# A change to a kernel

A Trainium2 kernel in raw Bass. Each change is traced through the code before it is run; then its result is given, and at the end why.

## The inputs

The reference program's inputs, by name, type and shape:

~~~text
L0_attn_x: float32 [4, 256, 256]
L0_attn_Wq: float32 [128, 256]
L0_attn_Wk: float32 [128, 256]
L0_attn_Wv: float32 [256, 256]
L0_attn_Wog: float32 [256, 256]
L0_attn_Wig: float32 [8, 256]
L0_attn_big: float32 [8]
L0_attn_Wfg: float32 [8, 256]
L0_attn_bfg: float32 [8]
L0_attn_gamma: float32 [8, 32]
L0_attn_Wout: float32 [256, 256]
L0_ffn_router_w: float32 [16, 256]
L0_ffn_expert_bias: float32 [16]
L0_ffn_gate_proj: float32 [16, 256, 224]
L0_ffn_up_proj: float32 [16, 256, 224]
L0_ffn_down_proj: float32 [16, 224, 256]
L1_attn_Wq: float32 [128, 256]
L1_attn_Wk: float32 [128, 256]
L1_attn_Wkg1: float32 [16, 256]
L1_attn_Wkg2: float32 [128, 16]
L1_attn_bkg2: float32 [128]
L1_attn_Wv: float32 [256, 256]
L1_attn_Wg: float32 [256, 256]
L1_attn_bg: float32 [256]
L1_attn_Wo: float32 [256, 256]
L1_ffn_gate_weight: float32 [32, 256]
L1_ffn_gate_up_proj: float32 [32, 192, 256]
L1_ffn_down_proj: float32 [32, 256, 96]
L1_ffn_layer_alpha: float32 []
~~~

## The kernel

This version passes the check below. Parts that the changes do not touch are left out, as marked.

~~~python
import itertools
from contextlib import ExitStack
import concourse.bass as bass
from concourse import mybir
ALU = mybir.AluOpType
ACT = mybir.ActivationFunctionType
F32 = mybir.dt.float32
F32R = mybir.dt.float32r
BF16 = mybir.dt.bfloat16
U32 = mybir.dt.uint32
I32 = mybir.dt.int32
AX_X = mybir.AxisListType.X
P = 128
BANK = 512
def build_kernel(nc, a, out):
    B, S, D = a["x"].shape
    T = B * S
    NT = T // P
    KD = D // P
    TB = S // P
    HALF = NT // 2
# ... lines 22 to 34 left out
    E0, I0 = a["gateup0"].shape[0], a["gateup0"].shape[2] // 2
    PAIR, QUAD = 2, 4
    E1, I1 = a["gateup1"].shape[0] * QUAD, a["gateup1"].shape[2] // 2 // QUAD
# ... lines 38 to 41 left out
    with ExitStack() as ctx:
        def sb(name, shape, dt=F32):
            return ctx.enter_context(nc.sbuf_tensor(name, shape, dt))
        def sem(name):
            return ctx.enter_context(nc.semaphore(name))
        PS = ctx.enter_context(nc.psum_tensor("PS", [P, 8, BANK], F32))
        def bank(n):
            return PS[:, n, :]
        TOP0 = 4
        SLOT_TILES = (T * TOP0 - E0) // P + E0
        FEWEST = T * TOP0 // P
        TABLE = 48
        xg = nc.dram_tensor("xg", (E0 * T, D), F32).ap()
        yg = nc.dram_tensor("yg", (SLOT_TILES * P, D), F32).ap()
# ... lines 56 to 66 left out
        bg = sb("bg", [1, D])
        wkg2 = sb("wkg2", [16, P])
        iota_e = sb("iota_e", [P, E1])
        first8 = sb("first8", [P, 8])
        sums = sb("sums", [P, E0 + E1 + NH1])
        wr_sum = sums[:, 0:E0 + E1]
        head_sum = sums[:, E0 + E1:E0 + E1 + NH1]
        block2 = sb("block2", [P, 2, 2 * NH1])
        sel0 = sb("sel0", [P, B * NH0], F32R)
        rep1 = sb("rep1", [P, 8, P], F32R)
        earlier = sb("earlier", [P, P], BF16)
# ... lines 78 to 85 stand in the diff
        XL = sb("XL", [P, KD, T], F32R)
        HTH, HTL = XH, XL
        OGATE = sb("OGATE", [P, NT, D])
        HC = sb("HC", [P, NT, D])
        QT = sb("QT", [P, T])
        LT = QT[0:2 * (E0 + E1), :]
        VXC = NT * NH0 * (DV0 + 1)
        FA_WORDS = KD * T + KD * W0C + VXC + DV0 + 2 * T + KD * D + 2 * BANK
        SQ = sb("SQ", [P, 4, D])
        FA = sb("FA", [P, FA_WORDS])
        at = 0
        def take(n):
            nonlocal at
            at += n
            return FA[:, at - n:at]
# ... lines 101 to 113 left out
        OT = take(KD * T).rearrange("p (k t) -> p k t", k=KD)
        GLA_WORDS = at
        packed_at = FA[:, 0:NT * E0 * TOP0].rearrange("p (t e k) -> p t e k", t=NT, e=E0)
        packed_sum = FA[:, 512:512 + NT * TOP0]
        packed_off = FA[:, 576:576 + E0]
        passed = FA[0:1, 1024:1024 + TABLE * E0].rearrange("p (i e) -> p i e", i=TABLE)
# ... lines 120 to 129 stand in the diff
        MD = 2 * D
        SLOT = 2 * MG + 2 * MD
# ... lines 132 to 141 left out
        W1T = XB[:, :, :].rearrange("p t d -> p (t d)")[:, 0:KD * W1C].rearrange("p (k n) -> p k n", k=KD)
# ... lines 143 to 147 left out
        WRT = sb("WRT", [P, KD, E0 + E1])
        WRC = E0 + E1
        WRS = sb("WRS", [P, KD, 2 * WRC], F32R)
        GI = sb("GI", [P, S])
        GF = sb("GF", [P, S])
        slots_f = GI[:, 0:NT * TOP0]
        ranked = GF[:, 0:HALF * E0 * TOP0].rearrange("p (t e k) -> p t e k", t=HALF, e=E0)
        etiles, elast, efirst = [GI[:, NT * TOP0 + n * E0:NT * TOP0 + (n + 1) * E0] for n in range(3)]
# ... lines 156 to 177 left out
        LG = sb("LG", [P, NT, E1])
        PR = sb("PR", [P, NT, E1])
        picks = PR[:].rearrange("p t e -> p (t e)").bitcast(BF16).rearrange("p (t e k) -> p t e k", t=NT, e=E0)
        EQ = sb("EQ", [P, NT, E1])
        rsum = sb("rsum", [P, NT])
        rbest = sb("rbest", [P, NT])
        top = sb("top", [P, NT, 8])
        tix = sb("tix", [P, NT, 8], U32)
        slots, packed = [tix[:].rearrange("p t k -> p (t k)")[:, c:c + NT * TOP0] for c in (0, NT * TOP0)]
        tif = sb("tif", [P, NT, 8])
        t1 = sb("t1", [P, NT, 8])
# ... lines 189 to 194 stand in the diff
        SIL = sb("SIL", [P, 2, 256])
        WEIGHTS = [WW[:, 0, :], WW[:, 1, :], WW[:, 2, :], SIL[:].rearrange("p a c -> p (a c)")[:, 0:3 * P]]
# ... lines 197 to 242 left out
        dve_chain = sem("dve_chain")
# ... lines 244 to 268 left out
        x_act = sem("x_act")
# ... lines 270 to 272 left out
        rt_exp = sem("rt_exp")
        weights_ready = sem("weights_ready")
# ... lines 275 to 302 left out
        xg_zero = sem("xg_zero")
        mask_ready = sem("mask_ready")
# ... lines 305 to 311 stand in the diff
        gu_split = sem("gu_split")
        sx_tp = sem("sx_tp")
# ... lines 314 to 323 left out
        back_used = sem("back_used")
        stored_to = sem("stored_to")
        yg_zero = sem("yg_zero")
# ... lines 327 to 329 left out
            def link(self, ins):
                ins.then_inc(self.s, 1)
                self.n += 1
                self.eng.wait_ge(self.s, self.n)
# ... lines 334 to 341 left out
        def col(ap, n):
            return ap.unsqueeze(2).broadcast_to([P, ap.shape[1], n])
# ... lines 344 to 346 left out
        def wait_x(eng, n, t):
            before = (n - 1) * (NT // 2)
            if t // 2 % 2:
                eng.wait_ge(x_act, NT + before + 2 * (t // 4) + t % 2 + 1)
            else:
                eng.wait_ge(x_dve, before + 2 * (t // 4) + t % 2 + 1)
        class Moe:
            def __init__(self, n, E, I, pair, parts, chunks, top):
# ... lines 355 to 364 left out
            def part(self, u, j):
# ... lines 366 to 370 left out
            def buffers(self, par):
# ... lines 372 to 378 left out
                else:
                    g = [FA[:, 0:n], RA[:, 0:n], RA[:, n:2 * n]]
                    d = [FA[:, GLA_WORDS:GLA_WORDS + self.dcols], RA[:, 2 * n:2 * n + self.dcols],
                         flat(W1H)[:, 0:self.dcols]]
                return g + d
        MOES = [Moe(0, E0, I0, 1, 1, 2, 4), Moe(1, E1, I1, PAIR, QUAD // PAIR, 3, 8)]
# ... lines 385 to 411 left out
                        fn((pos - lag) % m.body, base + m.total + pos - lag)
        LN_BASE = (0, 2, 2 + NT // 2, 3 + NT // 2)
# ... lines 414 to 419 stand in the diff
        FOLD_COPY_AT, FOLD_AT = 4, 8
        SCALE_AT, SCALED_AT = 3 * NH0, 4 * NH0 - 2
# ... lines 422 to 424 left out
        def _(sp):
            sp.dma_start(XT, a["xT"].rearrange("(k p) t -> p k t", p=P)).then_inc(ld_xt, 16)
            sp.dma_start(W0T, a["w0T"].rearrange("(k p) n -> p k n", p=P)).then_inc(ld_w0, 16)
            consts = [(ident[:], a["ident"]), (identb[:], a["identb"]), (futb[:], a["futb"]),
                      (head_masks[:], a["head_masks"]), (gate_b[:], a["gate_b"]), (gamma[:], a["gamma"]),
                      (bias_r0[:], a["bias_r0"]), (alpha[:], a["alpha"]), (bkg[:], a["bkg"]), (bg[:], a["bg"]),
                      (wkg2[:], a["wkg2T"]), (iota_e[:], a["iota_e"]), (first8[:], a["first8"]),
# ... lines 432 to 439 left out
            def load_expert(m, e, par, free_at):
# ... lines 441 to 444 left out
                sp.dma_start(land_g.rearrange("p (k c) -> p k c", k=KD),
                             gate_up[bass.ds(e, 1)].rearrange("o (k p) i -> p (o k) i", p=P)
                             ).then_inc(ld_exp[par], 16)
                sp.dma_start(land_d.rearrange("p (c d) -> p c d", d=D),
                             src[bass.ds(e, 1)].rearrange("o (c p) d -> p (o c) d", p=m.IP)
# ... lines 450 to 463 left out
        def _(pool):
# ... lines 465 to 475 left out
            ch.link(pool.memset(round_mark[:], 0.0))
# ... lines 477 to 487 left out
            def split_expert(m, par, loaded, free_at, ordinal):
# ... lines 489 to 491 left out
                pool.tensor_tensor(round_mark[:, 0:1], round_mark[:, 1:2], round_mark[:, 2:3], ALU.add)
# ... lines 493 to 506 left out
            pool.tensor_tensor(round_mark[:, 0:1], round_mark[:, 1:2], round_mark[:, 2:3], ALU.add).then_inc(gu_split, 3)
            ch.n += 6
            for t in range(NT):
                pool.wait_ge(hc_ready, t + 1)
                pool.tensor_tensor(OGATE[:, t, :], OGATE[:, t, :], HC[:, t, :], ALU.mult).then_inc(og_ready, 1)
# ... lines 512 to 526 stand in the diff
                g, gh, gl, d, dh, dl = m.slot(e)
                pool.wait_ge(ld_exp[e % 2], loads * (e // 2 + 1))
                pool.wait_ge(sgu_done, free_at)
                pool.tensor_tensor(round_mark[:, 0:1], round_mark[:, 1:2], round_mark[:, 2:3], ALU.add)
# ... lines 531 to 534 left out
                pool.tensor_tensor(round_mark[:, 0:1], round_mark[:, 1:2], round_mark[:, 2:3], ALU.add)
                pool.tensor_scalar(dh, d, 1.0, 0.0, ALU.mult, ALU.add).then_inc(pool_chain, 1)
                pool.wait_ge(pool_chain, chained + 2 * e + 2)
# ... lines 538 to 558 stand in the diff
            pool.wait_ge(q_ready, 4)
            g, gh, gl, d, dh, dl = m.buffers(0)
            done = chained + 2 * EB[1]
# ... lines 562 to 579 left out
            pool.wait_ge(weights_ready, 2)
# ... lines 581 to 586 left out
        def _(act):
# ... lines 588 to 601 left out
            act.dma_start(xg.rearrange("(n p) d -> p n d", p=P),
                          EQ[:].rearrange("p t e -> p (t e)").unsqueeze(1).broadcast_to([P, E0 * NT, D])
                          ).then_inc(xg_zero, 16)
            ch.link(act.activation(GF[:], bank(1)[:, 0:S], ACT.Tanh, bias=gate_bs[:, 1:2], scale=1.0 / CAP))
            ch.link(act.activation(GF[:], GF[:], ACT.Exp, scale=-CAP))
# ... lines 607 to 611 left out
            for t in range(NT):
                act.wait_ge(vo_mm, t + 1)
                act.activation(VX[:, t, :, 0:DV0], bank(6 + t % 2)[:, 0:D].rearrange("p (h v) -> p h v", h=NH0), ACT.Copy)
                act.activation(OGATE[:, t, :], bank(6 + t % 2)[:, D:2 * D], ACT.Sigmoid).then_inc(vo_done, 1)
            act.wait_ge(nl_ready, 1)
            act.activation(NL[:], NL[:], ACT.Exp).then_inc(floor_ready, 1)
# ... lines 618 to 627 left out
            def half_x(f):
                for t in range(f * HALF, (f + 1) * HALF):
                    act.wait_ge(lg_ready, t + 1)
                    act.activation(XB[:, t, :], y_bank(t)[:, 0:D], ACT.Identity, bias=nb[:, t:t + 1],
                                   scale=rstd[:, t:t + 1]).then_inc(x_act, 1)
            def half_rstd(f):
                tiles = slice(f * HALF, (f + 1) * HALF)
                act.wait_ge(ln_var, f + 1)
                act.activation(rstd[:, tiles], rv[:, tiles], ACT.Sqrt).then_inc(ln_rstd, 1)
            for u in range((B + 1) * NH0):
                b, h = u // NH0, u % NH0
                if b < B:
                    act.wait_ge(r_ready, u + 1)
                    if u >= 2:
                        act.wait_ge(w_ready, u - 1)
                    c = 32 * b + HEAD_ORDER[h]
# ... lines 644 to 649 stand in the diff
                if b >= 1 and h == EVAC_AT:
                    act.wait_ge(av_done, b * NH0)
# ... lines 652 to 654 left out
                    if b == B:
                        for p in range(HALF // 2):
                            turned_hi(p)
                        warm(ACT.Sqrt)
                if b >= 1 and h in SQUARE_AT:
                    square((b - 1) * TB + SQUARE_AT.index(h))
            def head_rstd(n, nh, tiles=slice(0, NT)):
# ... lines 662 to 664 left out
                act.activation(hr[:, tiles, 0:nh], hr[:, tiles, 0:nh], ACT.Sqrt).then_inc(rstd_ready, 1)
# ... lines 666 to 670 left out
            def layernorm(n, dst):
# ... lines 672 to 675 left out
                for t in range(NT):
                    if t // 2 % 2:
                        act.activation(dst[:, t, :], bank(4 + t // 2)[:, (t % 2) * D:(t % 2 + 1) * D], ACT.Identity,
                                       bias=nb[:, t:t + 1], scale=rstd[:, t:t + 1]).then_inc(x_act, 1)
                warm(ACT.Exp)
# ... lines 681 to 683 left out
            def router_exp(n, E):
                act.wait_ge(rt_max, n + 1)
                act.activation(PR[:, :, 0:E], LG[:, :, 0:E], ACT.Exp).then_inc(rt_exp, 1)
                warm(ACT.Silu)
            def moe_act(m):
                IP, I = m.IP, m.I
                def silu(pos, u, j):
                    s, q = (pos * m.parts + j) % 2, m.part(u, j)
# ... lines 692 to 700 left out
            room = xg.rearrange("(n p) d -> n p d", p=P)
            rows = {}
            row_regs = [act.alloc_register(f"row{j}") for j in range(ROWS_AT_ONCE)]
            def load_tile(i):
                if i % ROWS_AT_ONCE == 0:
# ... lines 706 to 716 stand in the diff
                I, IP, IC, N = MOES[0].I, MOES[0].IP, MOES[0].IC, SLOT_TILES
                def tokens_hi(i):
                    act.wait_ge(sx_tp, i + 1)
# ... lines 720 to 730 stand in the diff
                for i in range(N + 3):
                    if i + 1 < N:
# ... lines 733 to 751 left out
                    if 0 <= i - 2 < N:
                        v = i - 2
                        act.wait_ge(tiles_done, v + 1)
                        if v >= 4:
                            act.wait_ge(yg_st[v % 4], 16 * (v // 4))
                        act.activation(YO[:, v % 4, :], bank(6 + v % 2)[:, 0:D], ACT.Copy).then_inc(y_evac, 1)
            def layernorm_pairs(dst, hi):
                warm(ACT.Sqrt)
                for p in range(NT // 2):
# ... lines 761 to 763 left out
                    if p % 2:
                        act.wait_ge(ln_bias, LN_BASE[1] + p + 1)
                        for t in (2 * p, 2 * p + 1):
                            act.activation(dst[:, t, :], XB[:, t, :], ACT.Identity, bias=nb[:, t:t + 1],
                                           scale=rstd[:, t:t + 1]).then_inc(x_act, 1)
# ... lines 769 to 772 left out
            head_rstd(0, NH0, slice(HALF, NT))
# ... lines 774 to 776 left out
            for p in range(HALF // 2, NT // 2):
                turned_hi(p)
            half_rstd(1)
# ... lines 780 to 786 stand in the diff
            for hf in range(2):
                act.wait_ge(g_mm, hf + 1)
# ... lines 789 to 795 left out
            for hf in range(2):
                act.wait_ge(kg_abs, hf + 1)
                exps = ch.mark(act.activation(KGL[:, halves[hf]], KGL[:, halves[hf]], ACT.Exp, scale=-1.0))
# ... lines 799 to 804 left out
            for hf in range(2):
                act.wait_ge(kg_log_sigmoid, hf + 1)
                act.activation(DEC[:, halves[hf]], KG[:, halves[hf]], ACT.Exp, scale=1.0 / GATE_NORM
# ... lines 808 to 812 left out
            for p in range(NT // 2):
                act.wait_ge(og_mm, p + 1)
                act.activation(OGATE[:, 2 * p:2 * p + 2, :], bank(6 + p % 2).rearrange("p (t d) -> p t d", t=2),
# ... lines 816 to 823 left out
            layernorm(2, XB)
            hi_parts(3, XH)
            evacuate_logits()
            router_exp(1, E1)
# ... lines 828 to 830 left out
        def _(dve):
            ch = Counter(dve, dve_chain)
            dve.memset(zb[:], 0.0).then_inc(zb_set, 1)
            dve.memset(EQ[:], 0.0).then_inc(zero_set, 1)
# ... lines 835 to 901 left out
            def head_var(n, nh, eps, src, tiles=slice(0, NT)):
                ch.link(dve.tensor_scalar(hs[:, tiles, 0:nh], src, nh / D, eps, ALU.mult, ALU.add))
                dve.reciprocal(hr[:, tiles, 0:nh], hs[:, tiles, 0:nh]).then_inc(var_ready, 1)
            early, early_rest = hs[:, 0:HALF, 0:NH0], hs[:, 0:HALF, NH0:2 * NH0]
            early_scale, early_square = hr[:, 0:HALF, 0:NH0], hr[:, 0:HALF, NH0:2 * NH0]
            def early_guess():
                dve.wait_ge(sq_read, HALF)
# ... lines 909 to 931 left out
            def half_tiles(f):
                return range(f * HALF, (f + 1) * HALF)
# ... lines 934 to 936 left out
            def half_var(f, stats):
                tiles = slice(f * HALF, (f + 1) * HALF)
                ch.need(stats)
                for t in half_tiles(f):
                    ins = dve.bn_aggr(mv[:, t, :], st[:, t, :])
                ch.link(ins)
                ch.link(dve.tensor_scalar(rv[:, tiles], mv[:, tiles, 1], EPS_LN, None, ALU.add))
                dve.reciprocal(rv[:, tiles], rv[:, tiles]).then_inc(ln_var, 1)
            def half_logits(f):
                tiles = slice(f * HALF, (f + 1) * HALF)
                dve.wait_ge(ln_rstd, f + 1)
                dve.scalar_tensor_tensor(out=nb[:, tiles], in0=mv[:, tiles, 0], scalar=-1.0, in1=rstd[:, tiles],
                                         op0=ALU.mult, op1=ALU.mult).then_inc(ln_bias, 1)
                dve.wait_ge(ln_bias, f + 1)
                for t in half_tiles(f):
                    ins = dve.scalar_tensor_tensor(out=LG[:, t, E0:2 * E0], in0=wr0_sum, scalar=nb[:, t:t + 1],
                                                   in1=bias_r0[:], op0=ALU.mult, op1=ALU.add)
                ch.link(ins)
                for t in half_tiles(f):
                    dve.scalar_tensor_tensor(out=LG[:, t, 0:E0], in0=y_bank(t)[:, D:DR], scalar=rstd[:, t:t + 1],
                                             in1=LG[:, t, E0:2 * E0], op0=ALU.mult, op1=ALU.add).then_inc(lg_ready, 1)
            def half_picks(f):
                tiles = slice(f * HALF, (f + 1) * HALF)
                for t in half_tiles(f):
                    dve.wait_ge(lg_ready, t + 1)
                    ins = dve.max(top[:, t, :], LG[:, t, 0:E0])
                ch.link(ins)
# ... lines 964 to 973 stand in the diff
            def half_slots(f):
                n, shape = HALF * TOP0, [P, HALF, E0, TOP0]
                dve.wait_ge(rank_mm, f + 1)
                ranks = bank(2 + f)[:, 0:HALF * E0].rearrange("p (t e) -> p t e", t=HALF)
                ch.link(dve.tensor_tensor(ranked, picks[:, f * HALF:(f + 1) * HALF], ranks.unsqueeze(3).broadcast_to(shape),
                                          ALU.mult))
                ch.link(dve.tensor_reduce(slots_f[:, f * n:(f + 1) * n].rearrange("p (t k) -> p t k", t=HALF),
                                          ranked.rearrange("p t e k -> p t k e"), AX_X, ALU.add))
# ... lines 982 to 987 stand in the diff
                ch.link(dve.tensor_copy(tile_no[:, 0:E1], iota_e[0:1, :]))
                ch.link(dve.tensor_scalar(tile_no[:, E1:TABLE], iota_e[0:1, 0:TABLE - E1], float(E1), None, ALU.add))
            for u in range((B + 1) * NH0):
# ... lines 991 to 1005 left out
                if b >= 1 and h == EVAC_AT:
# ... lines 1007 to 1010 left out
                    if b == B:
                        for p in range(HALF // 2):
                            turned_lo(p)
                if b >= 1 and h in HEADS_AT:
                    mlstm_heads((b - 1) * TB + HEADS_AT.index(h))
# ... lines 1016 to 1019 left out
                if b >= 1 and h in SUMS_AT:
                    head_sums((b - 1) * TB + SUMS_AT.index(h), NH0)
# ... lines 1022 to 1029 left out
            head_var(0, NH0, EPS_M, hs[:, HALF:NT, 0:NH0], slice(HALF, NT))
# ... lines 1031 to 1078 left out
            def softmax(n, E):
# ... lines 1080 to 1086 left out
                dve.wait_ge(rt_exp, n + 1)
# ... lines 1088 to 1101 left out
            def normalise(dst, src, k, floor):
                ch.link(dve.tensor_reduce(rsum[:], src[:, :, 0:k], AX_X, ALU.add))
                if floor is not None:
                    ch.link(dve.tensor_scalar(rsum[:], rsum[:], floor, None, ALU.max))
                ch.link(dve.reciprocal(rsum[:], rsum[:]))
                return dve.tensor_tensor(dst[:, :, 0:k], src[:, :, 0:k], col(rsum[:], k), ALU.mult)
# ... lines 1108 to 1121 left out
            def combine(m, i):
# ... lines 1123 to 1128 left out
                shape = [P, NT, e1 - e0, k]
# ... lines 1130 to 1143 left out
            def moe_dve(m):
                I, IP = m.I, m.IP
                W = I // m.pair
                def gate_up(pos, u, part):
                    s = (pos * m.parts + part) % 2
                    dve.wait_ge(sil_done, m.part(u, part) + 1)
                    if part == 0:
                        wait_past(dve, ht_done, u - 1)
                    t, first = pos % m.units, pos // m.units
                    for j in range(m.pair):
                        e = first * m.group + part * m.pair + j
                        if isinstance(u, int):
                            c = CW[:, t, e:e + 1]
                        else:
                            round_ = (u - (UB[m.n] + pos)) // m.units
                            c = CW[:, t, bass.ds(round_ * m.group + e, 1)]
                        h = (part * m.pair + j) * W
# ... lines 1161 to 1172 left out
            def tile_tables():
                counts = bank(3)[:, HALF * E0:(HALF + 1) * E0]
                big = float(1 << 23)
# ... lines 1176 to 1178 left out
                ch.link(dve.tensor_tensor_scan(elast, etiles, etiles, 0.0, ALU.add, ALU.max))
                dve.tensor_tensor(efirst, elast, etiles, ALU.subtract)
                shape = [1, TABLE, E0]
                dve.wait_ge(w_split, 5)
                dve.tensor_scalar(room_left, etiles[0:1, :], -1.0, float(NT), ALU.mult, ALU.add)
                ch.link(dve.tensor_tensor(passed, elast[0:1, :].unsqueeze(1).broadcast_to(shape),
# ... lines 1185 to 1213 stand in the diff
                def tokens_lo(i):
                    dve.wait_ge(sx_hi, i + 1)
                    c = slice((i % 8) * P, (i % 8 + 1) * P)
                    dve.tensor_tensor(XL[:, :, c], bank(2 + i % 2)[:, 0:D].rearrange("p (k c) -> p k c", k=KD),
                                      XH[:, :, c].bitcast(F32), ALU.subtract).then_inc(sx_lo, 1)
                tokens_lo(0)
                for i in range(N + 1):
                    if i + 1 < N:
                        tokens_lo(i + 1)
                    if i < N:
                        dve.wait_ge(ssil_done, i + 1)
                        if i >= 2:
                            dve.wait_ge(sht_done, i - 1)
                        dve.tensor_tensor(HH[:, i % 2, 0:I], SIL[:, i % 2, 0:I], bank(i % 2)[:, I:2 * I], ALU.mult
                                          ).then_inc(sh_ready, 1)
                    if i >= 1:
                        v = i - 1
# ... lines 1231 to 1241 stand in the diff
                            ins.then_inc(back_used, 1)
                        else:
                            ch.link(ins)
                    dve.wait_ge(back_used, t + 1)
                    return ch.mark(dve.bn_stats(st[:, t, :], XB[:, t, :]))
# ... lines 1247 to 1253 left out
                def scale(p):
# ... lines 1255 to 1258 left out
                    if p % 2 == 0:
                        for t in (2 * p, 2 * p + 1):
                            dve.tensor_scalar(dst[:, t, :], XB[:, t, :], mv[:, t, 0:1], rstd[:, t:t + 1], ALU.subtract,
# ... lines 1262 to 1276 left out
                    ch.need(stats)
                    variance(p)
# ... lines 1279 to 1292 stand in the diff
                dve.tensor_scalar(KG[:, hf * BANK:(hf + 1) * BANK], bank(6 + hf), bkg[:, 0:1], None,
                                  ALU.add).then_inc(g_read, 1)
# ... lines 1295 to 1319 left out
            for r in range(4):
                dve.wait_ge(yg_st[r], 16 * len(range(r, SLOT_TILES, 4)))
# ... lines 1322 to 1357 left out
            normalise(t2, t1, 8, 1e-12).then_inc(weights_ready, 1)
            dve.wait_ge(weights_ready, 2)
# ... lines 1360 to 1365 left out
        def _(pe):
            def mm3(o, lhs, rhs, start, stop):
                n = 3 * len(lhs)
                i = 0
                for (lh, ll), (rh, rl) in zip(lhs, rhs):
                    for l, r in ((lh, rh), (lh, rl), (ll, rh)):
                        ins = pe.matmul(o, l, r, start=start and i == 0, stop=stop and i == n - 1,
                                        skip_group_check=True)
# ... lines 1374 to 1411 left out
            def decays(u):
# ... lines 1413 to 1419 left out
                pe.matmul(own, identb[:], futb[:].unsqueeze(1).broadcast_to([P, 2, P]), start=False, stop=True,
                          skip_group_check=True).then_inc(r_ready, 1)
# ... lines 1422 to 1460 left out
            def fold_products():
# ... lines 1462 to 1465 left out
                one = VXF[:, DV0:DV0 + 1].broadcast_to([P, P])
                for k in range(KD + 1):
                    for n in range(KD):
                        c = (k * KD + n) * P
                        ins = pe.matmul(bank(7)[:, k * E0:(k + 1) * E0], turned[:, c:c + P] if k < KD else one,
                                        WRT[:, n, 0:E0], start=(k == 0 and n == 0), stop=(n == KD - 1),
                                        skip_group_check=True)
# ... lines 1473 to 1481 left out
            def project_tile(t):
                o, c = y_bank(t), slice(t * P, (t + 1) * P)
                pe.wait_ge(lo_done, t // 2 + 1)
                pe.matmul(o[:, 0:D], ident[:], XA[:, t, :], start=True, stop=True, skip_group_check=True)
                for k in range(KD):
                    pe.matmul(o[:, D:DR], XT[:, k, c], WRT[:, k, 0:E0], start=False, stop=False, skip_group_check=True)
                lhs = [(HTH[:, k, c], HTL[:, k, c]) for k in range(KD)]
                mm3(o[:, 0:DR], lhs, ws(WO0H, WO0L, 0, DR), False, True).then_inc(y_done, 1)
            def ranks(f):
                pe.wait_ge(mask_ready, f + 1)
                pe.wait_ge(x_act, 2 + f)
                out = bank(2 + f)
                first, more = f * HALF, f
                tiles = lambda c0, n: out[:, c0 * E0:(c0 + n) * E0].rearrange("p (n e) -> p n e", n=n)
                taken = lambda t: chosen[:, t * E0:(t + 1) * E0].unsqueeze(1)
                pe.matmul(out[:, 0:HALF * E0], earlier[:], chosen[:, first * E0:(first + HALF) * E0], start=True, stop=False,
                          skip_group_check=True)
                for t in range(first + HALF - 1 + more):
                    at = max(t + 1 - first, 0)
                    n = HALF + more - at
                    pe.matmul(tiles(at, n), onesb, taken(t).broadcast_to([P, n, E0]), start=False, stop=False,
# ... lines 1503 to 1508 stand in the diff
                if b >= 1:
                    pe.wait_ge(hc_ready, b * TB)
# ... lines 1511 to 1519 left out
            for p in range((B + 1) * NH0 // 2):
# ... lines 1521 to 1533 left out
                if u == B * NH0 + EVAC_AT - 1:
                    for q in range(HALF // 2):
# ... lines 1536 to 1571 left out
            def moe_pe(m):
# ... lines 1573 to 1576 left out
                def gate_up(pos, u, j):
# ... lines 1578 to 1581 left out
                    wait_past(pe, h_ready, m.part(u, j) - 1)
# ... lines 1583 to 1586 left out
                def turn(pos, u):
                    s = pos % 2
                    pe.wait_ge(h_ready, m.part(u, m.parts - 1) + 1)
# ... lines 1590 to 1604 left out
            def sparse_pe():
# ... lines 1606 to 1633 left out
                def down(i):
# ... lines 1635 to 1639 left out
                    dh, dl = [W3[0:IP, bass.ds(pars[i], 1), c:c + MD].rearrange("p o (c d) -> p (o c) d", c=IC)
# ... lines 1641 to 1659 left out
            for t in range(HALF):
# ... lines 1661 to 1663 left out
            for q in range(HALF // 2, NT // 2):
                heads_turned(q)
            for t in range(HALF, NT):
                if t == NT - 2:
# ... lines 1668 to 1673 stand in the diff
            def feature_major(b0, c, done, after=None):
                for hf in range(2):
# ... lines 1676 to 1687 left out
            def spread(v):
# ... lines 1689 to 1691 left out
                for hf in range(2):
                    for i, part in enumerate((VTH, VTL)):
                        ins = pe.matmul(bank(2 * s + hf), rep1[:, v % 8, :], part[:, v // 8, hf * BANK:(hf + 1) * BANK],
# ... lines 1695 to 1713 left out
            def output_gate(t):
# ... lines 1715 to 1722 left out
                if t % 2:
                    for part in (BGH, BGL):
                        ins = pe.matmul(b, rep1[0:1, 0, 0:1].broadcast_to([1, P]),
                                        part.unsqueeze(1).broadcast_to([1, 2, D]), start=False, stop=True,
                                        skip_group_check=True)
# ... lines 1728 to 1758 left out
            for p in range(NT // 2):
                for t in range(2):
                    for k in range(KD):
                        o, part = bank(p)[:, (2 * t + k) * P:(2 * t + k + 1) * P], OT[:, k, (2 * p + t) * P:(2 * p + t + 1) * P]
# ... lines 1763 to 1773 left out
            transposes(3, XB, lambda t: wait_x(pe, 2, t))
# ... lines 1775 to 1781 left out
    B, S, D = g["L0_attn_x"].shape
    P = 128
# ... lines 1784 to 1854 left out
~~~

## The check

Each version is built for the chip and then run in the instruction-level simulator with its race detector on. The run must end, and the outputs must be finite and agree with the reference within bounds. A version can fail by a data race, a semaphore race, a deadlock, NaN or inf, wrong values, a read of memory that it has not written, or a refusal by the build. The simulator fills memory that was never written with NaN and refuses most reads of bytes that still belong to an earlier tile.

## Change 1, to the kernel above

~~~diff
--- before.py
+++ after.py
@@ -78,8 +78,9 @@
         tile_no = sb("tile_no", [1, TABLE])
         chosen, onesb = zb[:, 0:NT * E0], zb[:, NT * E0:NT * E0 + P]
         room_first = zb[0:1, NT * E0 + P:NT * E0 + P + E0]
-        tile_needs, tiles_to, tile_rows, stores_to = [
-            bg[:, c:c + n].bitcast(I32) for c, n in ((0, TABLE), (TABLE, E0), (TABLE + E0, TABLE), (2 * TABLE + E0, 2))]
+        tile_needs, tile_rows, tile_level, tiles_to, stores_to = [
+            bg[:, c:c + n].bitcast(I32) for c, n in ((0, TABLE), (TABLE, TABLE), (2 * TABLE, TABLE), (3 * TABLE, E0),
+                                                     (3 * TABLE + E0, 2 * TOP0))]
         XA = sb("XA", [P, NT, D])
         XB = sb("XB", [P, NT, D])
         XH = sb("XH", [P, KD, T], F32R)
@@ -120,10 +121,12 @@
         tile_no_f = FA[0:1, 1024 + TABLE * E0:1024 + TABLE * E0 + TABLE]
         room_left = FA[0:1, 1856:1856 + E0]
         row_f = FA[0:1, 1920:1920 + TABLE]
-        fours = FA[0:1, 1984:1985]
+        fours = FA[0:1, 1872:1872 + TOP0]
+        reached = FA[0:1, 1984:1984 + E0 * TOP0]
         XG = FA[:, 2048:3072].rearrange("p (s d) -> p s d", s=4)
         YO = FA[:, 3072:4096].rearrange("p (s d) -> p s d", s=4)
         BACK = [FA[:, c:c + 4 * D].rearrange("p (s d) -> p s d", s=4) for c in (4096, 5120, 6144, 7168, 8192, 0, 1024)]
+        BACK.append(OGATE[:, 0:4, :])
         OSQ = [SQ[:].rearrange("p a d -> p (a d)"), QS[:, 0, :]]
         KG, KGL = OT[:, 0, :], OT[:, 1, :]
         MG = KD * 2 * I0
@@ -189,6 +192,7 @@
         t2 = sb("t2", [P, NT, 8])
         t3 = sb("t3", [P, NT, 8])
         CW = sb("CW", [P, NT, E1])
+        iota_down = CW[:].rearrange("p t e -> p (t e)")[:, 0:E0]
         EG = sb("EG", [P, 2, MG])
         ED = sb("ED", [P, 2, MD])
         round_mark = sb("round_mark", [P, 3])
@@ -305,7 +309,9 @@
         rank_mm = sem("rank_mm")
         slots_ready = sem("slots_ready")
         tables_ready = sem("tables_ready")
-        scattered = sem("scattered")
+        scattered = [sem(f"scattered{k}") for k in range(TOP0)]
+        level = sem("level")
+        picked_mm = sem("picked_mm")
         xg_ld = [sem(f"xg_ld{i}") for i in range(4)]
         yg_st = [sem(f"yg_st{i}") for i in range(4)]
         back_ld = [sem(f"back_ld{i}") for i in range(len(BACK))]
@@ -414,6 +420,9 @@
         SQUARES_AT = 12
         LATE_VALUES_AT = 3
         DISPATCH_AT = 7
+        YG_ZERO_AT = 28
+        EARLY_TILES = 12
+        WEIGH_AT, PACK_AT, STORES_AT = (8, 10, 12), (14, 16, 18), 20
         ROWS_AT_ONCE = 4
         FLOOR_AT, EVAC_AT, TOKENS_AT = 2, 1, 4
         HEADS_AT, SQUARE_AT, SUMS_AT = (4, 5), (5, 6), (6, 7)
@@ -512,15 +521,36 @@
             split(BGH, BGL, bg[:]).then_inc(w_split, 1)
             chained = ch.n - 6
             pool.wait_ge(xg_zero, 16)
-            for t in range(NT):
-                if t % HALF == 0:
-                    pool.wait_ge(slots_ready, t // HALF + 1)
-                pool.wait_ge(x_act, t + 1)
-                for k in range(TOP0):
-                    n = t * TOP0 + k
-                    pool.indirect_dma_start(
-                        out=xg, out_offset=bass.IndirectOffsetOnAxis(ap=slots[:, n:n + 1], axis=0),
-                        in_=XB[:, t, :], in_offset=None).then_inc(scattered, 16)
+            def scatter(t, k):
+                n = t * TOP0 + k
+                pool.indirect_dma_start(
+                    out=xg, out_offset=bass.IndirectOffsetOnAxis(ap=slots[:, n:n + 1], axis=0),
+                    in_=XB[:, t, :], in_offset=None).then_inc(scattered[k], 16)
+            def landed(k):
+                pool.wait_ge(scattered[k], 16 * NT)
+                if k > 0:
+                    pool.wait_ge(level, k)
+                pool.tensor_tensor(round_mark[:, 0:1], round_mark[:, 1:2], round_mark[:, 2:3], ALU.add).then_inc(level, 1)
+            pool.wait_ge(slots_ready, 1)
+            pool.wait_ge(x_act, HALF)
+            for k in range(TOP0 - 1):
+                for t in range(HALF):
+                    scatter(t, k)
+            for t in range(HALF // 2):
+                scatter(t, TOP0 - 1)
+            pool.wait_ge(slots_ready, 2)
+            pool.wait_ge(x_act, NT)
+            for k in range(TOP0 - 1):
+                for t in range(HALF, NT):
+                    scatter(t, k)
+                    if k > 0 and t == HALF + 1:
+                        landed(k - 1)
+            for t in range(HALF // 2, NT):
+                scatter(t, TOP0 - 1)
+                if t == HALF // 2 + 1:
+                    landed(TOP0 - 2)
+            landed(TOP0 - 1)
+            pool.wait_ge(level, TOP0)
             pool.wait_ge(tables_ready, 1)
             for e in range(3, m.E):
                 free_at = pool.value_load(tiles_to[0:1, e - 3:e - 2], min_val=1, max_val=SLOT_TILES)
@@ -538,21 +568,20 @@
                 pool.tensor_tensor(dl, d, dh.bitcast(F32), ALU.subtract).then_inc(exp_split, 1)
             pool.wait_ge(packed_ready, 1)
             most = [16 * len(range(r, SLOT_TILES, 4)) for r in (0, 3)]
-            stores = [pool.value_load(stores_to[0:1, n:n + 1], min_val=16, max_val=most[n]) for n in range(2)]
-            for r in range(4):
-                pool.wait_ge(yg_st[r], stores[r // 3])
-                pool.tensor_tensor(round_mark[:, 0:1], round_mark[:, 1:2], round_mark[:, 2:3], ALU.add
-                                   ).then_inc(stored_to, 1)
-                pool.wait_ge(stored_to, r + 1)
-            for t in range(NT):
-                if t >= len(BACK):
-                    pool.wait_ge(back_used, t - len(BACK) + 1)
-                for k in range(TOP0):
+            for k in range(TOP0):
+                stores = [pool.value_load(stores_to[0:1, 2 * k + n:2 * k + n + 1], min_val=16, max_val=most[n])
+                          for n in range(2)]
+                for r in range(4):
+                    pool.wait_ge(yg_st[r], stores[r // 3])
+                    pool.tensor_tensor(round_mark[:, 0:1], round_mark[:, 1:2], round_mark[:, 2:3], ALU.add
+                                       ).then_inc(stored_to, 1)
+                    pool.wait_ge(stored_to, 4 * k + r + 1)
+                for t in range(NT):
                     n = t * TOP0 + k
                     pool.indirect_dma_start(
-                        out=BACK[t % len(BACK)][:, k, :], out_offset=None, in_=yg,
+                        out=BACK[t][:, k, :], out_offset=None, in_=yg,
                         in_offset=bass.IndirectOffsetOnAxis(ap=packed[:, n:n + 1], axis=0)
-                        ).then_inc(back_ld[t % len(BACK)], 16)
+                        ).then_inc(back_ld[t], 16)
             m = MOES[1]
             had = loads * (EB[1] // 2)
             pool.wait_ge(tiles_done, SLOT_TILES)
@@ -644,6 +673,10 @@
                     act.activation(EW[:, u % 2, 0:S], bank(u % 2)[:, 0:S], ACT.Exp, bias=ATF[:, 0, 0, c:c + 1])
                     act.activation(EW[:, u % 2, S:S + P], bank(u % 2)[:, S:S + P], ACT.Exp,
                                    bias=ATF[:, 0, 1, c:c + 1]).then_inc(e_ready, 1)
+                if u == YG_ZERO_AT:
+                    act.dma_start(yg.rearrange("(n p) d -> p n d", p=P),
+                                  EQ[:].rearrange("p t e -> p (t e)").unsqueeze(1).broadcast_to([P, SLOT_TILES, D])
+                                  ).then_inc(yg_zero, 16)
                 if u == FOLD_COPY_AT:
                     act.wait_ge(fold_tp, 1)
                     act.activation(SQ[:, 0:2, :].rearrange("p a d -> p (a d)"), bank(6), ACT.Copy).then_inc(fold_copied, 1)
@@ -706,11 +739,15 @@
                     act.load(row_regs, tile_rows[0:1, i:i + ROWS_AT_ONCE])
                     for j, reg in enumerate(row_regs):
                         rows[i + j] = act.snap(reg, min_val=0, max_val=E0 * NT - 1)
+                if i < EARLY_TILES:
+                    act.wait_ge(level, act.value_load(tile_level[0:1, i:i + 1], min_val=1, max_val=TOP0))
+                elif i == EARLY_TILES:
+                    act.wait_ge(level, TOP0)
                 act.dma_start(XG[:, i % 4, :], room[bass.ds(rows[i], 1)].rearrange("o p d -> p (o d)")
                               ).then_inc(xg_ld[i % 4], 16)
             def store_tile(i):
                 act.wait_ge(y_evac, i + 1)
-                if i == FEWEST:
+                if i == 0:
                     act.wait_ge(yg_zero, 16)
                 act.dma_start(yg[i * P:(i + 1) * P, :], YO[:, i % 4, :]).then_inc(yg_st[i % 4], 16)
             def sparse_act():
@@ -720,11 +757,7 @@
                     c = slice((i % 8) * P, (i % 8 + 1) * P)
                     act.activation(XH[:, :, c], bank(2 + i % 2)[:, 0:D].rearrange("p (k c) -> p k c", k=KD), ACT.Copy
                                    ).then_inc(sx_hi, 1)
-                act.dma_start(yg[FEWEST * P:, :].rearrange("(n p) d -> p n d", p=P),
-                              EQ[:].rearrange("p t e -> p (t e)").unsqueeze(1).broadcast_to([P, SLOT_TILES - FEWEST, D])
-                              ).then_inc(yg_zero, 16)
                 act.wait_ge(tables_ready, 1)
-                act.wait_ge(scattered, 16 * NT * TOP0)
                 for i in range(3):
                     load_tile(i)
                 tokens_hi(0)
@@ -780,7 +813,7 @@
             warm(ACT.Exp)
             half_x(1)
             act.wait_ge(rt_max, 1)
-            act.activation(t3[:, :, 0:TOP0], t1[:, :, 0:TOP0], ACT.Exp).then_inc(rt_exp, 1)
+            act.activation(LG[:, :, E0:2 * E0], LG[:, :, E0:2 * E0], ACT.Exp).then_inc(rt_exp, 1)
             warm(ACT.Silu)
             sparse_act()
             layernorm_pairs(XA, XH)
@@ -964,10 +997,13 @@
                 for t in half_tiles(f):
                     ins = dve.max_index(tix[:, t, :], top[:, t, :], LG[:, t, 0:E0])
                 ch.link(ins)
-                ch.link(dve.tensor_copy(tif[:, tiles, :], tix[:, tiles, :]))
+                ch.link(dve.tensor_scalar(t1[:, tiles, 0:TOP0], tix[:, tiles, 0:TOP0], -1.0, None, ALU.mult))
+                for t in half_tiles(f):
+                    ins = dve.max(tif[:, t, :], t1[:, t, :])
+                ch.link(ins)
                 shape = [P, HALF, E0, TOP0]
                 with nc.allow_low_precision(reason="the picks are zero or one"):
-                    ch.link(dve.tensor_tensor(picks[:, tiles], iota_e[:, 0:E0].unsqueeze(1).unsqueeze(3).broadcast_to(shape),
+                    ch.link(dve.tensor_tensor(picks[:, tiles], iota_down.unsqueeze(1).unsqueeze(3).broadcast_to(shape),
                                               tif[:, tiles, 0:TOP0].unsqueeze(2).broadcast_to(shape), ALU.is_equal))
                     dve.tensor_reduce(chosen[:, f * HALF * E0:(f + 1) * HALF * E0].rearrange("p (t e) -> p t e", t=HALF),
                                       picks[:, tiles], AX_X, ALU.add).then_inc(mask_ready, 1)
@@ -982,6 +1018,8 @@
                 dve.tensor_copy(slots[:, f * n:(f + 1) * n], slots_f[:, f * n:(f + 1) * n]).then_inc(slots_ready, 1)
             def dispatch_constants():
                 dve.memset(onesb, 1.0)
+                dve.memset(t1[:], -float(E1))
+                dve.tensor_scalar(iota_down, iota_e[:, 0:E0], -1.0, None, ALU.mult)
                 dve.tensor_scalar(room_first, iota_e[0:1, 0:E0], float(T), None, ALU.mult)
                 ch.link(dve.scalar_tensor_tensor(out=earlier[:], in0=futb[:], scalar=0.0, in1=identb[:],
                                                  op0=ALU.is_equal, op1=ALU.subtract))
@@ -1185,29 +1223,49 @@
                                           tile_no[:].unsqueeze(2).broadcast_to(shape), ALU.is_le))
                 dve.tensor_reduce(tile_no_f, passed, AX_X, ALU.add)
                 ch.link(dve.tensor_copy(tiles_to, elast[0:1, :]))
+                dve.wait_ge(picked_mm, 1)
+                dve.scalar_tensor_tensor(
+                    out=reached.rearrange("p (e k) -> p e k", e=E0),
+                    in0=bank(4)[0:1, 0:E0 * TOP0].rearrange("p (e k) -> p e k", e=E0), scalar=1.0,
+                    in1=elast[0:1, :].unsqueeze(2).broadcast_to([1, E0, TOP0]), op0=ALU.min, op1=ALU.mult)
+                dve.tensor_scalar(tile_level, tile_no_f, TOP0 - 1.0, 1.0, ALU.min, ALU.add)
                 ch.link(dve.tensor_scalar(tile_needs, tile_no_f, E0 - 1.0, 1.0, ALU.min, ALU.add))
                 ch.link(dve.tensor_tensor(passed, passed, room_left.unsqueeze(1).broadcast_to(shape), ALU.mult))
                 ch.link(dve.tensor_reduce(row_f, passed, AX_X, ALU.add))
                 ch.link(dve.tensor_tensor(row_f, row_f, tile_no[:], ALU.add))
                 dve.tensor_scalar(tile_rows, row_f, E0 * NT - 1.0, None, ALU.min).then_inc(tables_ready, 1)
-            def pack_slots():
+            def pick_weights(part):
+                if part == 0:
+                    dve.wait_ge(rt_exp, 1)
+                    ch.link(dve.tensor_tensor(packed_at, picks, LG[:, :, E0:2 * E0].unsqueeze(3).broadcast_to(
+                        [P, NT, E0, TOP0]), ALU.mult))
+                elif part == 1:
+                    ch.link(dve.tensor_reduce(t3[:, :, 0:TOP0], packed_at.rearrange("p t e k -> p t k e"), AX_X, ALU.add))
+                else:
+                    normalise(t2, t3, TOP0, None).then_inc(weights_ready, 1)
+            def pack_slots(part):
                 shape = [P, NT, E0, TOP0]
-                ch.link(dve.scalar_tensor_tensor(out=packed_off, in0=iota_e[:, 0:E0], scalar=-float(NT), in1=efirst,
-                                                 op0=ALU.mult, op1=ALU.add))
-                ch.link(dve.tensor_scalar(packed_off, packed_off, float(P), None, ALU.mult))
-                ch.link(dve.tensor_tensor(packed_at, picks,
-                                          packed_off.unsqueeze(1).unsqueeze(3).broadcast_to(shape), ALU.mult))
-                ch.link(dve.tensor_reduce(packed_sum.rearrange("p (t k) -> p t k", t=NT),
-                                          packed_at.rearrange("p t e k -> p t k e"), AX_X, ALU.add))
-                ch.link(dve.tensor_tensor(packed_sum, packed_sum, slots_f, ALU.add))
-                dve.tensor_copy(packed, packed_sum)
-                last = elast[0:1, E0 - 1:E0]
+                if part == 0:
+                    ch.link(dve.scalar_tensor_tensor(out=packed_off, in0=iota_e[:, 0:E0], scalar=-float(NT), in1=efirst,
+                                                     op0=ALU.mult, op1=ALU.add))
+                    ch.link(dve.tensor_scalar(packed_off, packed_off, float(P), None, ALU.mult))
+                    ch.link(dve.tensor_tensor(packed_at, picks,
+                                              packed_off.unsqueeze(1).unsqueeze(3).broadcast_to(shape), ALU.mult))
+                elif part == 1:
+                    ch.link(dve.tensor_reduce(packed_sum.rearrange("p (t k) -> p t k", t=NT),
+                                              packed_at.rearrange("p t e k -> p t k e"), AX_X, ALU.add))
+                else:
+                    ch.link(dve.tensor_tensor(packed_sum, packed_sum, slots_f, ALU.add))
+                    dve.tensor_copy(packed, packed_sum)
+            def store_counts():
                 big = float(1 << 23)
-                ch.link(dve.tensor_scalar(fours, last, 1.6, 0.25, ALU.add, ALU.mult))
+                ch.link(dve.tensor_reduce(fours, reached.rearrange("p (e k) -> p k e", e=E0), AX_X, ALU.max))
+                ch.link(dve.tensor_scalar(fours, fours, 1.6, 0.25, ALU.add, ALU.mult))
                 ch.link(dve.tensor_scalar(fours, fours, big, None, ALU.add))
                 ch.link(dve.tensor_scalar(fours, fours, -big, 16.0, ALU.add, ALU.mult))
-                dve.tensor_copy(stores_to[:, 0:1], fours)
-                dve.tensor_scalar(stores_to[:, 1:2], fours, 16.0 * len(range(3, SLOT_TILES, 4)), None, ALU.min
+                to = stores_to.rearrange("p (k n) -> p k n", n=2)
+                dve.tensor_copy(to[:, :, 0], fours)
+                dve.tensor_scalar(to[:, :, 1], fours, 16.0 * len(range(3, SLOT_TILES, 4)), None, ALU.min
                                   ).then_inc(packed_ready, 1)
             def sparse_dve():
                 I, IP, IC, N = MOES[0].I, MOES[0].IP, MOES[0].IC, SLOT_TILES
@@ -1231,11 +1289,17 @@
                         dve.wait_ge(shh_done, v + 1)
                         dve.tensor_tensor(EHL[0:IP, v % 2, 0:IC * P], bank(4 + v % 2)[0:IP, 0:IC * P],
                                           EHH[0:IP, v % 2, 0:IC * P].bitcast(F32), ALU.subtract).then_inc(shl_done, 1)
+                    if i in WEIGH_AT:
+                        pick_weights(WEIGH_AT.index(i))
+                    if i in PACK_AT:
+                        pack_slots(PACK_AT.index(i))
+                    if i == STORES_AT:
+                        store_counts()
             def combine_tokens(dst, lo, hi):
                 def weigh(t):
-                    dve.wait_ge(back_ld[t % len(BACK)], 16 * TOP0 * (t // len(BACK) + 1))
+                    dve.wait_ge(back_ld[t], 16 * TOP0)
                     for k in range(TOP0):
-                        ins = dve.scalar_tensor_tensor(out=XB[:, t, :], in0=BACK[t % len(BACK)][:, k, :],
+                        ins = dve.scalar_tensor_tensor(out=XB[:, t, :], in0=BACK[t][:, k, :],
                                                        scalar=t2[:, t, k:k + 1], in1=XB[:, t, :], op0=ALU.mult,
                                                        op1=ALU.add)
                         if k == TOP0 - 1:
@@ -1279,14 +1343,11 @@
                 scale(NT // 2 - 1)
                 low(NT // 2 - 1)
             dve.wait_ge(slots_ready, 2)
-            dve.tensor_tensor(t1[:, :, 0:TOP0], top[:, :, 0:TOP0], top[:, :, 0:1].broadcast_to([P, NT, TOP0]),
+            dve.tensor_tensor(LG[:, :, E0:2 * E0], LG[:, :, 0:E0], top[:, :, 0:1].broadcast_to([P, NT, E0]),
                               ALU.subtract).then_inc(rt_max, 1)
             tile_tables()
-            pack_slots()
-            dve.wait_ge(rt_exp, 1)
-            normalise(t2, t3, TOP0, None).then_inc(weights_ready, 1)
+            sparse_dve()
             dve.wait_ge(weights_ready, 1)
-            sparse_dve()
             combine_tokens(XA, XL, XH)
             for hf in range(2):
                 dve.wait_ge(g_mm, 3 + hf)
@@ -1503,6 +1564,12 @@
                               skip_group_check=True)
                 pe.matmul(tiles(0, HALF), onesb[0:1, :], room_first.unsqueeze(1).broadcast_to([1, HALF, E0]), start=False,
                           stop=True, skip_group_check=True).then_inc(rank_mm, 1)
+            def picked_experts():
+                pe.wait_ge(x_act, HALF)
+                for t in range(NT):
+                    ins = pe.matmul(bank(4)[:, 0:E0 * TOP0], onesb, picks[:, t].rearrange("p e k -> p (e k)"),
+                                    start=(t == 0), stop=(t == NT - 1), skip_group_check=True)
+                ins.then_inc(picked_mm, 1)
             def heads_to_tokens(b):
                 pe.wait_ge(ao_evac, 2 * (b + 1))
                 pe.wait_ge(fold_ready, 1)
@@ -1668,6 +1735,7 @@
                     pe.wait_ge(lo_done, NT // 2)
                 project_tile(t)
             ranks(1)
+            picked_experts()
             sparse_pe()
             transposes(1, XA, lambda t: wait_x(pe, 1, t))
             pe.wait_ge(w_split, 4)
~~~

### Trace

1. The hunks in order.
 - `bg` is recut into five tables.
 - `fours` becomes 4 words at FA 1872, `reached` takes FA 1984 onward, and `BACK` gains `OGATE[:, 0:4, :]`.
 - `iota_down` lies in `CW`.
 - `scattered` becomes four semaphores; `level` and `picked_mm` are new.
 - Timing constants are added.
 - Pool scatters in rounds of k, and gathers in rounds of k.
 - The `yg` zero fill moves to u = 28 and covers all of `yg`.
 - ACT loads wait on `level` and the first store waits on `yg_zero`. The Exp moves to `LG`.
 - DVE sorts the picks through `t1`; weights, packing and store counts move into the sparse loop.
 - PE adds `picked_experts` on bank 4.

2. Sizes. `BACK[t]` is now indexed by t over eight entries, each `4 * D` = 1024 words, so D = 256 and KD = 2. `HEADS_AT` has two entries per b with stride TB, so TB = 2 fits S = 256; with NT = 8, T is 1024. `EQ` flattened is one row of D, so E1 = 32. `LG[:, t, E0:2 * E0]` and `packed_at` ending at 512 give E0 = 16. SLOT_TILES = (4096 - 16)//128 + 16 = 47, below TABLE = 48.

3. Do the recut tables collide? In `bg`: 0–48, 48–96, 96–144, 144–160, 160–168, inside 256. In FA: `passed` ends at 1024 + 768 = 1792, `tile_no_f` at 1840, `room_left` at 1872, `fours` at 1876, `row_f` spans 1920–1968, and `reached` ends at 1984 + 64 = 2048, where `XG` begins. Nothing overlaps. Pool's split reads `bg` first, and `dve.wait_ge(w_split, 5)` precedes every table write.

4. Does the sort keep the pick mask? `t1` is filled with -32 and its first four columns take -index. `dve.max` over eight entries returns descending values, so expert indices ascend, with the pads last. `iota_down` is -iota, so `is_equal` compares like with like, -0 included. `dispatch_constants` writes `iota_down` and `t1` before its linked instruction. The call sites of `half_picks` are left out.
 Slots, picks and weights all use the sorted k order: `ranked` multiplies `picks`, and `t3` reduces `picks * LG`.

5. Do the weights get the right numbers? DVE writes `LG[:, :, 0:E0]` minus the top value into the upper half of LG. ACT waits `rt_max` 1 and exponentiates values at or below zero for the chosen experts, which cannot overflow. Part 0 waits `rt_exp` 1 at i = 8, the reduction follows at i = 10 and `normalise` at i = 12. The old LG upper half was last read by the logits, ahead of this write on DVE and behind `slots_ready` 2. Combine still waits `weights_ready` 1.

6. Scatter rounds by hand. After `slots_ready` 1 and `x_act` 4, k = 0..2 go for t = 0..3, then k = 3 for t = 0, 1. After both halves: k = 0 for t = 4..7; k = 1 for t = 4, 5, then `landed(0)` waits 128 on `scattered[0]`, all eight issued. `landed(1)` comes inside k = 2 likewise. `landed(2)` comes after k = 3, t = 3, with all eight k = 2 scatters issued. `landed(3)` comes last. Each wait is the full total, so the warning about partial DMA counts in the Trainium skill's page "DMA: Bandwidth & Descriptors" does not bite.

7. Are the `round_mark` writes ordered? `landed(k)` for k > 0 waits `level` k, and the expert loop waits `level` 4. `landed(0)` has no explicit wait on the earlier write that incremented `gu_split`. Both are Pool instructions on the same partitions, so their order has to come from the waits between them. Later `og_ready` multiplies on Pool come after that write, and Pool's `x_act` waits ahead of the scatters follow them through the gated heads. The suspicion does not hold.

8. Is a tile loaded before its rows land? Sorted position k holds an expert at least k, so expert e appears only at positions up to e. `tile_level` is min(e, 3) + 1: tile 0 of expert 0 needs round 0 only; expert 2 needs three rounds; expert 3 and beyond need all four. Tiles 12 and later wait all four. Concurrent scatters hit other experts' rows. `xg_zero` precedes all scatters, so pad rows are zero. `tile_level` is written before the `tables_ready` increment that ACT waits on.

9. Bank 4. `pe.matmul(bank(4)[:, 0:E0 * TOP0], onesb, ...)` waits `x_act` 4. The map `y_bank` is left out; `ranks` takes bank 2 after `x_act` 2 and bank 3 after 3, which agrees with tile 2 in bank 4. The logits read precedes, since ACT waits `lg_ready`. The first matmul has start, t = 7 has stop. `picks` is complete because `ranks(1)` waited `mask_ready` 2. DVE reads the bank after `picked_mm` 1, with one PSUM input. The sparse loop's first transpose into bank 4 depends on `sh_ready`, which DVE gives after `tile_tables`. Ordered.

10. Store counts. `reached` is min(count, 1) times the expert's last tile; its max over e gives L for round k. Rounding (L + 1.6)/4 gives 1 for L = 1..4, 2 for L = 5, and 12 for L = 47; times 16 is at most 192, and column 1 is capped at 176 for r = 3. All 47 tiles are stored, so no count is unreachable. Each `yg_st[r]` store follows the landing of its predecessor through the `v >= 4` wait, so 16 per store is exact.

11. Can Pool block the pipeline? Its gathers come after every expert split of `MOES[0]`, so in the sparse loop PE never waits for something behind them. `packed_ready` arrives at i = 20 of DVE's loop, and DVE needs no gather before `combine_tokens`. ACT's `level` waits need only Pool's scatters, whose inputs ACT and DVE have already supplied. No cycle appears.

12. Do earlier gathers overwrite live data? BACK[5] and BACK[6] cover FA 0–2048, holding the packing scratch and tables. All of that is consumed before `packed_ready`; `packed` itself is in `tix`. The older gathers already ran beside trailing tiles past `last`, so the pipeline's working buffers must lie outside the other regions. BACK[7] in OGATE: its mLSTM users feed the projections, finished before scatter; ACT's next write waits `og_mm`, behind the x tiles that combine produces. `back_ld[t]` waits 64, the four complete gathers, and each of the eight tiles has its own `BACK` entry, so dropping Pool's `back_used` wait loses no reuse protection.

13. Is the `yg` zero fill safe? It reads EQ, still zero as the earlier `xg` fill needed, and u = 28 lies within the (B + 1)·NH0 = 40 trips for NH0 = 8. Store 0 now waits `yg_zero` 16, which orders the fill before all stores and gathers, and EQ's later reuse follows DVE's `yg_st` waits.

14. Weighing. No fault was found. The riskiest access is the early load of an `xg` tile while later rounds still scatter, closed by `act.wait_ge(level, act.value_load(tile_level[0:1, i:i + 1], ...))` with the ascending sort. Residual risk lies in left-out aliases of `CW`, OGATE and banks. The forecast is a pass.

Verdict before the run: it passes the check (chance of passing: 77 in 100).

### Result

The version passed the check.

## Why change 1 passed

A near version failed with a data race:

~~~text
RaceCondition: Single-core race (core 0)
READ(FA) without proper synchronization with prior op WRITE(FA) which is DVE instruction #238, but this READ is only synchronized with DVE instructions through #237.
Prior Instruction I-3364 : DVE TensorReduce wait:S[dve_chain]>=92 out=[dt.float32@FA_set+1792:[[9440, 1], [1, 48]]] in=[dt.float32@FA_set+1024:[[9440, 1], [16, 48], [1, 16]]] op=AluOpType.add axis=AxisListType.X 
[cut]
~~~

From that version to this one:

~~~diff
--- before.py
+++ after.py
@@ -551,4 +551,5 @@
                     landed(TOP0 - 2)
             landed(TOP0 - 1)
+            pool.wait_ge(level, TOP0)
             pool.wait_ge(tables_ready, 1)
             for e in range(3, m.E):
@@ -1222,5 +1223,5 @@
                                           tile_no[:].unsqueeze(2).broadcast_to(shape), ALU.is_le))
                 dve.tensor_reduce(tile_no_f, passed, AX_X, ALU.add)
-                dve.tensor_copy(tiles_to, elast[0:1, :])
+                ch.link(dve.tensor_copy(tiles_to, elast[0:1, :]))
                 dve.wait_ge(picked_mm, 1)
                 dve.scalar_tensor_tensor(
~~~

The easiest place to break is the new read of `tile_no_f` in `tile_tables`. `dve.tensor_reduce(tile_no_f, passed, AX_X, ALU.add)` carries no link, and the change adds `dve.tensor_scalar(tile_level, tile_no_f, ...)` ahead of the old reader `tile_needs`. What keeps it right is `ch.link(dve.tensor_copy(tiles_to, elast[0:1, :]))` between them: the copy follows the reduce on one in-order queue, and DVE waits for the copy's increment before going on. The kernel before the change had the same link ahead of `tile_needs`.

The near version drops that link. Its message names DVE instruction #238, a TensorReduce writing FA_set+1792 for 48 words. That is `tile_no_f`: 1024 + 48 × 16 = 1792. The read is synchronized only through #237. The message as printed does not name the reader; it is likely the `tile_level` instruction. The wait on `picked_mm` between them orders PE, not the reduce.

The rule behind the message: on VectorE a read after a write by the same engine needs a wait or an explicit drain. The Trainium skill's VectorE page agrees for trn2: the pipeline drain does not make such a read safe. The passing run settles the checker only; a chip run is not run.

The trace in hindsight. The forecast was right. Steps 6, 8 and 10 carried it: the full count of 128 per round, the ascending sort that bounds an expert's position, and the store counts of at most 192 and 176. Recounted, they hold.



The gap is in step 8, which closes `tile_level` by its place before `tables_ready` and never asks what orders its read of `tile_no_f`, the place where the near version's message reports the race. Step 7 did name the `level` wait of 4, the other line that the near version lacks; the message, which is about FA, does not concern it.

Steps 9, 12 and 13 leaned on left-out lines: `y_bank`, PE's turn into bank 4, and the aliases of EQ and OGATE. The pass settles these for the simulator.

To carry over. When a change adds an earlier reader of a value that an unlinked VectorE instruction wrote, find the link between that writer and the new reader, even when both run on the same engine.
